# A change to a kernel

A Trainium2 kernel in Tile. Each change is traced through the code before it is run; then its result is given, and at the end why.

## The inputs

From the reference program:

~~~python
kernel_name = 'mk_xattn_seq_d2_seqx_r4_71e0de'
~~~

The reference program's inputs, by name, type and shape:

~~~text
x: float32 [1, 2048, 256]
ctx_1024: float32 [1, 1601, 256]
mask_1x1xSxS_ik0: int32 [1, 1, 2048, 2048]
L0_xattn_attn_qkv_w: float32 [256, 768]
L0_xattn_attn_qkv_b: float32 [768]
L0_xattn_attn_proj_w: float32 [256, 256]
L0_xattn_attn_proj_b: float32 [256]
L0_xattn_crs_qkv_w: float32 [256, 768]
L0_xattn_crs_qkv_b: float32 [768]
L0_xattn_crs_proj_w: float32 [256, 256]
L0_xattn_crs_proj_b: float32 [256]
L0_xattn_mlp_fc1_w: float32 [256, 1024]
L0_xattn_mlp_fc1_b: float32 [1024]
L0_xattn_mlp_fc2_w: float32 [1024, 256]
L0_xattn_mlp_fc2_b: float32 [256]
L0_xattn_ada_w: float32 [256, 2304]
L0_xattn_ada_b: float32 [2304]
L1_xattn_sa_qw: float32 [256, 256]
L1_xattn_sa_qb: float32 [256]
L1_xattn_sa_kw: float32 [256, 256]
L1_xattn_sa_kb: float32 [256]
L1_xattn_sa_vw: float32 [256, 256]
L1_xattn_sa_vb: float32 [256]
L1_xattn_sa_ow: float32 [256, 256]
L1_xattn_sa_ob: float32 [256]
L1_xattn_ca_qw: float32 [256, 256]
L1_xattn_ca_qb: float32 [256]
L1_xattn_ca_kw: float32 [256, 256]
L1_xattn_ca_kb: float32 [256]
L1_xattn_ca_vw: float32 [256, 256]
L1_xattn_ca_vb: float32 [256]
L1_xattn_ca_ow: float32 [256, 256]
L1_xattn_ca_ob: float32 [256]
L1_xattn_w1: float32 [256, 1024]
L1_xattn_b1: float32 [1024]
L1_xattn_w2: float32 [1024, 256]
L1_xattn_b2: float32 [256]
L1_xattn_g1: float32 [256]
L1_xattn_be1: float32 [256]
L1_xattn_g2: float32 [256]
L1_xattn_be2: float32 [256]
L1_xattn_g3: float32 [256]
L1_xattn_be3: float32 [256]
~~~

## The kernel

This version passes the check below.

~~~python
from contextlib import ExitStack
import numpy as np
import concourse.bass as bass
import concourse.tile as tile
from concourse import bacc, mybir
from concourse.bass_utils import run_bass_kernel_spmd
from concourse.masks import make_identity
from concourse._compat import with_exitstack
F32 = mybir.dt.float32
F32R = mybir.dt.float32r
BF16 = mybir.dt.bfloat16
I32 = mybir.dt.int32
AF = mybir.ActivationFunctionType
ALU = mybir.AluOpType
AX = mybir.AxisListType
PSUM = bass.MemoryType.PSUM
DRAM = bass.MemoryType.DRAM
P = 128
D = 256
H = 16
HD = 16
NG = 4
S = 2048
SC = 1601
DFF = 1024
BLK = 512
NB = S // BLK
TPB = BLK // P
SCALE = 0.25
MASKED = -float(2**32)
CLAMP = float(2**31)
PH = 32
ONE = HD
VW = HD + 1
VROW = H * VW + PH - VW
NP = H // 2
EB = 5
WB = 5
HB = 9
AHEAD = 4
QSLOT = (0, 0, 1, 1)
KSLOT = (0, 1, 0, 1)
@with_exitstack
def two_layers(ctx: ExitStack, tc: tile.TileContext, a: dict, out: bass.AP):
    nc = tc.nc
    def pool(name, bufs=1, **kw):
        return ctx.enter_context(tc.tile_pool(name=name, bufs=bufs, **kw))
    ctx.enter_context(tc.manual_schedule(engines={mybir.EngineType.PE}))
    sb = pool("sb")
    ps = pool("ps", space=PSUM)
    dr = pool("dr", space=DRAM)
    def big_ps(dtype=F32):
        return ps.tile([P, 2, BLK], dtype, tag="s", bufs=3, name="s_ps")
    small = [1]
    def one_ps(dtype=F32, n=None):
        n = small[0] if n is None else n
        return ps.tile([P, BLK], dtype, tag=f"m{n}", bufs=1, name=f"m{n}_ps")
    ident = sb.tile([P, P], F32, tag="ident", name="ident")
    make_identity(nc, ident)
    ident16 = sb.tile([P, P], BF16, tag="ident16", name="ident16")
    nc.vector.tensor_copy(ident16, ident)
    ones = sb.tile([P, 1], F32, tag="ones", name="ones")
    nc.gpsimd.memset(ones, 1.0)
    minus_half = sb.tile([P, TPB], F32, tag="minus_half", name="minus_half")
    nc.gpsimd.memset(minus_half, -0.5)
    identR = sb.tile([P, P], F32R, tag="identR", name="identR")
    nc.vector.tensor_copy(identR, ident)
    negpad = sb.tile([P, TPB, P], F32R, tag="negpad", name="negpad")
    zero = sb.tile([P, TPB, P], F32, tag="osb", bufs=2, name="zero")
    nc.gpsimd.memset(zero, 0.0)
    nc.vector.tensor_copy(negpad, zero)
    fold = sb.tile([P, 2, 4, HD], F32, tag="fold", name="fold")
    heads = ident.rearrange("p (j r) -> p j r", j=4)
    nc.vector.tensor_copy(fold[:, 0], heads[:, :, :HD])
    nc.vector.tensor_copy(fold[:, 1], heads[:, :, ONE : ONE + 1].to_broadcast([P, 4, HD]))
    sel = sb.tile([P, 2, P], F32R, tag="sel", name="sel")
    for i in range(2):
        col = sb.tile([P, 1], F32, tag=f"col{i}", name="col")
        v = ident.rearrange("p (c x) -> p c x", c=2)[:, :, 2 * i : 2 * i + 2]
        nc.vector.tensor_reduce(col, v, AX.XY, ALU.add)
        nc.vector.tensor_copy(sel[:, i, :], col.to_broadcast([P, P]))
    c2 = sb.tile([2, D], F32, tag="o", name="c2")
    nc.sync.dma_start(c2, a["ctx"][0:2, :])
    pre = sb.tile([P, 3, 9 * D], F32, tag="kT", name="pre")
    ada_w, mod = pre[:, :2, :], pre[:2, 2, :]
    nc.sync.dma_start(ada_w, a["ada_w"])
    ada_b = sb.tile([2, 9 * D], F32, tag="V", name="ada_b")
    nc.sync.dma_start(ada_b, a["ada_b"].partition_broadcast(2))
    def along(row, n=TPB, parts=P):
        return row.unsqueeze(1).to_broadcast([parts, n, D])
    def x_in(b):
        return a["x"][b * BLK : (b + 1) * BLK, :].rearrange("(t p) d -> p t d", p=P)
    def load_x(src, b):
        t = sb.tile([P, TPB, D], F32, tag="x", bufs=2, name="x")
        nc.sync.dma_start(t, x_in(b) if src is None else src[b])
        return t
    def store_x(dst, b, t):
        d = dst[b] = dr.tile([P, TPB, D], F32, tag="xs", bufs=2 * NB, name="x_dr")
        nc.sync.dma_start(d, t)
    cols = sb.tile([P, 48], F32, tag="cols", name="cols")
    nc.sync.dma_start(cols, a["cols"])
    qkb = sb.tile([P, 4, 2, 2], F32, tag="qkb", name="qkb")
    src = a["cols"][:, :32].rearrange("(c i r) (t w g) -> g i c r t w", c=2, i=2, t=4, w=2)
    for g in range(NG):
        for i in range(2):
            at = (2 * g + i) * HD
            for c in range(2):
                nc.sync.dma_start(qkb[at : at + HD, :, :, c], src[g, i, c, :HD])
    mod_dr = dr.tile([2, 9 * D], F32, tag="mod", name="mod_dr")
    def load_rows(first, n, gate=None):
        t = sb.tile([P, 3, D], F32, tag="rows", name="rows")
        nc.sync.dma_start(
            t[:, :n, :], a["rows"][:, first * D : (first + n) * D].partition_broadcast(P)
        )
        if gate is not None:
            at = (gate * 3 + 2) * D
            for h in range(2):
                nc.sync.dma_start(
                    t[:, 1 + h, :], mod_dr[h : h + 1, at : at + D].partition_broadcast(P)
                )
        return t
    def load_attn(n):
        w = a[f"w_attn{n}"]
        t = sb.tile([P, 2, 2, 2, P], F32, tag="q", bufs=3, name="w_qk")
        for k in range(2):
            raw = sb.tile([P, 2 * BLK], F32, tag="e", bufs=EB, name="w_raw")
            nc.sync.dma_start(raw, w[:, k * 2 * BLK : (k + 1) * 2 * BLK])
            src = raw.rearrange("p (w g c i r) -> p w c g i r", w=2, g=NG, c=2, i=2)
            for qk in range(2):
                for c in range(2):
                    nc.gpsimd.tensor_copy(
                        t[:, k, qk, c, :].rearrange("p (g i d) -> p g i d", g=NG, i=2),
                        src[:, qk, c, :, :, :HD],
                    )
        wvp = sb.tile([P, 2, 2, D], F32, tag="w_vp", name="w_vp")
        nc.sync.dma_start(wvp, w[:, 2048:].rearrange("p (w k c) -> p w k c", w=2, k=2))
        bv = sb.tile([P, D], F32, tag="bv", name="bv")
        nc.sync.dma_start(bv, a["rows"][:, n * D : (n + 1) * D].partition_broadcast(P))
        return t, (wvp[:, 0], bv), wvp[:, 1]
    def load_mlp(i):
        t = []
        for n in range(4):
            t.append(sb.tile([P, 1024], F32, tag="w_mlp", bufs=WB, name="w_mlp"))
            nc.sync.dma_start(t[n], a[f"w_mlp{i}"][:, n * 1024 : (n + 1) * 1024])
        return t[:2], [v.rearrange("p (f c) -> p f c", c=D) for v in t[2:]]
    sc2 = sb.tile([2, D], F32, tag="e", bufs=EB, name="sc2")
    nc.scalar.activation(sc2, c2, AF.Silu)
    m = one_ps()
    for k in range(2):
        nc.tensor.transpose(m[:, 2 * k : 2 * k + 2], sc2[:, k * P : (k + 1) * P], ident[:2, :2])
    cT = sb.tile([P, 2, 2], F32, tag="cT", name="cT")
    nc.vector.tensor_copy(cT.rearrange("p k t -> p (k t)"), m[:, :4])
    for n0 in range(0, 9 * D, BLK):
        n = min(BLK, 9 * D - n0)
        m = one_ps()
        for k in range(2):
            nc.tensor.matmul(
                m[:2, :n], lhsT=cT[:, k, :], rhs=ada_w[:, k, n0 : n0 + n], start=k == 0, stop=k == 1
            )
        nc.vector.tensor_tensor(mod[:, n0 : n0 + n], m[:2, :n], ada_b[:, n0 : n0 + n], ALU.add)
    nc.sync.dma_start(mod_dr, mod)
    m = one_ps()
    for w in range(3):
        for t in range(2):
            for k in range(2):
                i = (w * 2 + t) * 2 + k
                at = (w * 3 + t) * D + k * P
                nc.tensor.transpose(m[:, 2 * i : 2 * i + 2], mod[:, at : at + P], ident[:2, :2])
    modc = sb.tile([P, 3, 2, 2, 2], F32, tag="modc", name="modc")
    nc.vector.tensor_copy(modc.rearrange("p w t k h -> p (w t k h)"), m[:, :24])
    for w in range(3):
        v = modc[:, w, 1, :, :].rearrange("p k h -> p (k h)")
        nc.vector.tensor_scalar(v, v, 1.0, None, ALU.add)
    def stage(shape, dtype=F32, name="t"):
        return sb.tile(shape, dtype, tag="stage", bufs=3, name=name)
    def normalized(dst, src, eps):
        st = sb.tile([P, TPB, 6], F32, tag="bn", bufs=2, name="bn")
        mv = sb.tile([P, TPB, 2], F32, tag="mv", bufs=2, name="mv")
        for i in range(TPB):
            nc.vector.bn_stats(st[:, i, :], src[:, i, :])
            nc.vector.bn_aggr(mv[:, i, :], st[:, i, :])
        ve = sb.tile([P, TPB], F32, tag="ve", bufs=2, name="ve")
        nc.vector.tensor_scalar(ve, mv[:, :, 1], eps, None, ALU.add)
        rs = sb.tile([P, TPB], F32, tag="rs", bufs=2, name="rs")
        nc.gpsimd.tensor_tensor(rs, ve, minus_half, ALU.pow)
        for i in range(TPB):
            nc.vector.tensor_scalar(
                dst[:, i, :], src[:, i, :], mv[:, i, 0:1], rs[:, i : i + 1], ALU.subtract, ALU.mult
            )
    def transposed(src, n, evacuate):
        hT = sb.tile([P, 2, BLK], F32, tag="hT", bufs=2, name="hT")
        s = big_ps()
        for k in range(2):
            for i in range((n + P - 1) // P):
                r = min(P, n - i * P)
                nc.tensor.transpose(
                    s[:, k, i * P : i * P + r], src[:r, i, k * P : (k + 1) * P], ident[:r, :r]
                )
            evacuate(k, hT[:, k, :n], s[:, k, :n])
        return hT
    def evac_copy(k, dst, src):
        if k == 0:
            nc.scalar.copy(dst, src)
        else:
            nc.vector.tensor_copy(dst, src)
    def modulated(w, b, src):
        half = b // (NB // 2)
        xn = stage([P, TPB, D], name="xn")
        normalized(xn, load_x(src, b), 1e-6)
        def evac(k, dst, src):
            shift = modc[:, w, 0, k, half : half + 1]
            scale = modc[:, w, 1, k, half : half + 1]
            if k == 0:
                nc.scalar.activation(dst, src, AF.Identity, bias=shift, scale=scale)
            else:
                nc.vector.tensor_scalar(dst, src, scale, shift, ALU.mult, ALU.add)
        return transposed(xn, BLK, evac)
    def halves(wqk, t, w, hT, b, n):
        s = big_ps()
        for c in range(2):
            for k in range(2):
                nc.tensor.matmul(
                    s[:, c, :n], lhsT=wqk[:, k, w, c, :], rhs=hT[:, k, :n],
                    start=k == 0, stop=k == 1,
                )
        hi = stage([P, 2, BLK], F32R, name="hi")
        lo = stage([P, 2, BLK], F32R, name="lo")
        for c in range(2):
            bias = qkb[:, t, w, c : c + 1]
            nc.scalar.activation(hi[:, c, :n], s[:, c, :n], AF.Identity, bias=bias)
            nc.vector.scalar_tensor_tensor(
                lo[:, c, :n], s[:, c, :n], bias, hi[:, c, :n].bitcast(F32), ALU.add, ALU.subtract
            )
        d = dr.tile([2, 2, P, BLK], F32, tag="qh" if w == 0 else "kh", bufs=NB, name="qk_dr")
        for i, t in enumerate((hi, lo)):
            nc.sync.dma_start(
                d[i, :, :, :n].rearrange("c p t -> p c t"), t[:, :, :n].bitcast(F32)
            )
        return d
    def spread(dst, d, slots, p0, p1, n):
        for c in range(2):
            for i, half in enumerate(slots):
                at = 64 * c + HD * i
                nc.sync.dma_start(
                    dst[at : at + HD].bitcast(F32),
                    d[half, c, p0 * HD : p1 * HD, :n].rearrange("(q d) t -> d q t", d=HD),
                )
    def project_keys(wqk, wvb, t, kT, V, hT, b, n):
        wv, bv = wvb
        even = n + n % 2
        if n % 2:
            nc.vector.tensor_copy(hT[:, :, n : n + 1], hT[:, :, n - 1 : n])
        d = halves(wqk, t, 1, hT, b, even)
        spread(kT[:, :, b * BLK : b * BLK + even], d, KSLOT, 0, NP, even)
        s = big_ps().rearrange("p a (t d) -> p (a t) d", d=D)
        for i in range((n + P - 1) // P):
            r = min(P, n - i * P)
            for k in range(2):
                nc.tensor.matmul(
                    s[:r, i, :], lhsT=hT[:, k, i * P : i * P + r], rhs=wv[:, k, :],
                    start=k == 0, stop=k == 1,
                )
        for r, i0, i1 in ((P, 0, n // P), (n % P, n // P, n // P + 1)):
            if r and i1 > i0:
                dst = V[:r, b * TPB + i0 : b * TPB + i1, : H * VW]
                nc.vector.tensor_tensor(
                    dst.rearrange("p t (h d) -> p t h d", h=H)[:, :, :, :HD],
                    s[:r, i0:i1, :].rearrange("p t (h d) -> p t h d", h=H),
                    along(bv[:r], i1 - i0, r).rearrange("p t (h d) -> p t h d", h=H),
                    ALU.add,
                )
    def attention(wp, kT, V, queries, keys, finish, masked=False):
        if masked:
            m = one_ps()
            for kt in range(S // P):
                nc.tensor.matmul(
                    m[:1, :VROW], lhsT=ones, rhs=V[:, kt, :],
                    start=kt == 0, stop=kt == S // P - 1,
                )
            vsum = sb.tile([1, VROW], F32, tag="vsum", name="vsum")
            nc.scalar.copy(vsum, m[:1, :VROW])
        block: list = [{} for _ in range(NB)]
        def mask_rows(b, qt):
            t = sb.tile([P, S], BF16, tag="w_mlp", bufs=WB, name="bias")
            block[b].setdefault("bias", []).append(t)
            for i in range(2):
                raw = stage([P, S // 2], I32, name="raw")
                q0 = b * BLK + qt * P
                nc.sync.dma_start(raw, a["mask"][q0 : q0 + P, i * (S // 2) : (i + 1) * (S // 2)])
                nc.gpsimd.tensor_scalar(
                    t[:, i * (S // 2) : (i + 1) * (S // 2)], raw, 0.0, MASKED, ALU.is_equal, ALU.mult
                )
        def mask_columns(b, kt):
            if kt % 2 == 0:
                t = sb.tile([P, 2, BLK], BF16, tag="hidden", bufs=HB, name="biasT")
                block[b].setdefault("biasT", []).append(t)
            m = one_ps(BF16)
            for qt in range(TPB):
                nc.tensor.transpose(
                    m[:, qt * P : (qt + 1) * P],
                    block[b]["bias"][qt][:, kt * P : (kt + 1) * P],
                    ident16,
                )
            nc.scalar.copy(block[b]["biasT"][kt // 2][:, kt % 2, :], m)
        def load_queries(u):
            u["q"] = sb.tile([P, 2, BLK], F32R, tag="q", bufs=3, name="q")
            spread(u["q"], queries[u["b"]], QSLOT, 2 * u["g"], 2 * u["g"] + 2, BLK)
        def maxima(u):
            b, g = u["b"], u["g"]
            k0, nk = keys(b)
            nk += nk % 2
            chunks = [(c, min(BLK, nk - c)) for c in range(0, nk, BLK)]
            u["chunks"] = len(chunks)
            def pair(qt, n, i):
                if "pm" not in u:
                    u["pm"] = sb.tile(
                        [P, TPB, 2, 2, len(chunks)], F32, tag="pm", bufs=2, name="pm"
                    )
                if masked and n == 0 and i == 0:
                    if g == 0 and b == 0:
                        mask_rows(b, qt)
                    if g == NG - 1 and b + 1 < NB:
                        mask_rows(b + 1, qt)
                c, nn = chunks[n]
                s = big_ps()
                for h in range(2):
                    nc.tensor.matmul(
                        s[:, h, :nn],
                        lhsT=u["q"][64 * h : 64 * h + 64, i, qt * P : (qt + 1) * P],
                        rhs=kT[64 * h : 64 * h + 64, 2 * g + i, k0 + c : k0 + c + nn],
                        start=True, stop=True,
                    )
                if masked:
                    for h in range(2):
                        nc.vector.tensor_tensor_reduce(
                            out=s[:, h, :], in0=s[:, h, :],
                            in1=block[b]["bias"][qt][:, c : c + nn],
                            scale=1.0, scalar=-3.0e38, op0=ALU.add, op1=ALU.max,
                            accum_out=u["pm"][:, qt, h, i, n : n + 1],
                        )
                else:
                    nc.vector.tensor_reduce(
                        u["pm"][:, qt, :, i, n], s[:, :, :nn], AX.X, ALU.max
                    )
            return [
                lambda qt=qt, n=n, i=i: pair(qt, n, i)
                for qt in range(TPB) for n in range(len(chunks)) for i in range(2)
            ]
        def negated(u):
            neg = sb.tile([P, TPB, 2, 2], F32, tag="neg", bufs=2, name="neg")
            nc.vector.tensor_reduce(
                neg.rearrange("p t c i -> p (t c i)"),
                u["pm"].rearrange("p t c i n -> p (t c i) n"), AX.X, ALU.max, negate=True,
            )
            if masked:
                if u["g"] == 0:
                    flag = sb.tile([P, TPB], F32, tag="flag", bufs=2, name="flag")
                    nc.vector.tensor_scalar(flag, neg[:, :, 0, 0], CLAMP, None, ALU.is_gt)
                    block[u["b"]]["flag"] = flag
                nc.vector.tensor_scalar(neg, neg, CLAMP, None, ALU.min)
            v = negpad.rearrange("p t (c x) -> p t c x", c=2)
            nc.vector.tensor_copy(v[:, :, :, 0:3:2], neg)
            nc.vector.tensor_tensor(
                v[:, :, :, 1:4:2], neg, v[:, :, :, 0:3:2].bitcast(F32), ALU.subtract
            )
        def as_rows(u):
            m = one_ps()
            for qt in range(TPB):
                nc.tensor.matmul(
                    m[:, qt * P : (qt + 1) * P], lhsT=negpad[:, qt, :], rhs=identR,
                    start=True, stop=True,
                )
            u["nm"] = sb.tile([P, BLK], F32R, tag="nm", bufs=2, name="nm")
            nc.scalar.copy(u["nm"], m)
        def rows_of_none(b):
            m = one_ps()
            for qt in range(TPB):
                nc.tensor.matmul(
                    m[:1, qt * P : (qt + 1) * P], lhsT=block[b]["flag"][:, qt : qt + 1],
                    rhs=ident, start=True, stop=True,
                )
            block[b]["none"] = sb.tile([1, BLK], F32, tag="none", name="none")
            nc.vector.tensor_copy(block[b]["none"], m[:1, :])
        def weights_of(u):
            b, g = u["b"], u["g"]
            k0, nk = keys(b)
            u["tiles"] = tiles = [(c // P, min(P, nk - c)) for c in range(0, nk, P)]
            u["e"] = {}
            def pair(kt, r, i):
                if masked and g == 0 and i == 0:
                    for k in ([0, 1, 2] if kt == 0 else [kt + 2]):
                        if k < S // P:
                            mask_columns(b, k)
                s = big_ps()
                at = k0 + kt * P
                for h in range(2):
                    nc.tensor.matmul(
                        s[:r, h, :],
                        lhsT=kT[64 * h : 64 * h + 64, 2 * g + i, at : at + r],
                        rhs=u["q"][64 * h : 64 * h + 64, i, :],
                        start=True, stop=False,
                    )
                for h in range(2):
                    nc.tensor.matmul(
                        s[:r, h, :],
                        lhsT=sel[64 * h : 64 * h + 64, i, :r],
                        rhs=u["nm"][64 * h : 64 * h + 64, :],
                        start=False, stop=not masked,
                    )
                if masked:
                    for h in range(2):
                        nc.tensor.matmul(
                            s[:, h, :], lhsT=ident16, rhs=block[b]["biasT"][kt // 2][:, kt % 2, :],
                            start=False, stop=True,
                        )
                e = u["e"][kt, i] = sb.tile([P, 2, BLK], F32, tag="e", bufs=EB, name="e")
                nc.scalar.activation(e[:r], s[:r], AF.Exp, scale=SCALE)
            return [lambda kt=kt, r=r, i=i: pair(kt, r, i) for kt, r in tiles for i in range(2)]
        def values_of(u):
            b, g = u["b"], u["g"]
            k0, _ = keys(b)
            tiles = u["tiles"]
            def add(kt, r, cut):
                if kt == 0:
                    u["av"] = one_ps(n=u["i"] % 2)
                last = kt == tiles[-1][0]
                for j in range(4):
                    e = u["e"][kt, j % 2]
                    h = NG * g + j
                    nc.tensor.matmul(
                        u["av"][PH * j : PH * (j + 1), cut],
                        lhsT=V[:r, k0 // P + kt, h * VW : h * VW + PH],
                        rhs=e[:r, j // 2, cut],
                        start=kt == 0,
                        stop=last and not masked,
                    )
                    if last and masked:
                        nc.tensor.matmul(
                            u["av"][PH * j : PH * (j + 1), :],
                            lhsT=vsum[:, h * VW : h * VW + PH],
                            rhs=block[b]["none"],
                            start=False, stop=True,
                        )
            steps: list = []
            for kt, r in tiles:
                if kt in (0, tiles[-1][0]):
                    steps += [lambda kt=kt, r=r: add(kt, r, slice(0, BLK)), None]
                else:
                    for hf in range(2):
                        cut = slice(hf * (BLK // 2), (hf + 1) * (BLK // 2))
                        steps.append(lambda kt=kt, r=r, cut=cut: add(kt, r, cut))
            return steps
        def copy_sums(u):
            u["sums"] = sb.tile([P, BLK], F32, tag="osb", bufs=2, name="osb")
            nc.scalar.copy(u["sums"], u["av"])
        def divide(u):
            b, g = u["b"], u["g"]
            if g == 0:
                block[b]["oT"] = sb.tile([P, 2, BLK], F32, tag="hT", bufs=2, name="oT")
            m = one_ps()
            nc.tensor.matmul(
                m, lhsT=fold.rearrange("p w j d -> p (w j d)"), rhs=u["sums"], start=True, stop=True
            )
            rd = sb.tile([P // 2, BLK], F32, tag="osb", bufs=2, name="rd")
            nc.vector.reciprocal(rd, m[P // 2 :, :])
            at = (g % 2) * (P // 2)
            nc.vector.tensor_tensor(
                block[b]["oT"][at : at + P // 2, g // 2, :], m[: P // 2, :], rd, ALU.mult
            )
        def project(b, n):
            y = one_ps().rearrange("p (t d) -> p t d", d=D)
            for q2 in range(2):
                qt = 2 * n + q2
                for k in range(2):
                    nc.tensor.matmul(
                        y[:, q2, :], lhsT=block[b]["oT"][:, k, qt * P : (qt + 1) * P],
                        rhs=wp[:, k, :], start=k == 0, stop=k == 1,
                    )
            finish(b, n, y, block[b])
        units = [{"b": b, "g": g, "i": b * NG + g} for b in range(NB) for g in range(NG)]
        todo = [(u, f) for u in units for f in maxima(u)]
        todo.reverse()
        later: list = []
        def take_maxima():
            if not todo:
                return
            u, f = todo.pop()
            f()
            if not todo or todo[-1][0] is not u:
                negated(u)
                later.append([3, lambda: as_rows(u)])
                if masked and u["g"] == 0:
                    later.append([12, lambda: rows_of_none(u["b"])])
        def tick():
            due = [x for x in later if x[0] <= 0]
            later[:] = [[n - 1, f] for n, f in later if n > 0]
            for _, f in due:
                f()
        load_queries(units[0])
        load_queries(units[1])
        first = len(maxima(units[0]))
        for n in range(first + AHEAD):
            small[0] = 1
            take_maxima()
            tick()
        pending: list = []
        for u in units:
            i = u["i"]
            small[0] = i % 2
            if i + 2 < len(units):
                load_queries(units[i + 2])
            second = weights_of(u)
            n1 = len(maxima(units[min(i + 1, len(units) - 1)]))
            n2 = len(second)
            for s2 in range(n2):
                if s2 == 3:
                    pending += values_of(u)
                for _ in range(n1 * (s2 + 1) // n2 - n1 * s2 // n2):
                    take_maxima()
                f = pending.pop(0) if pending else None
                if f:
                    f()
                second[s2]()
                tick()
                if s2 == 2:
                    small[0] = (i + 1) % 2
                if s2 == 2 and i:
                    w = units[i - 1]
                    copy_sums(w)
                    later.append([1, lambda w=w: divide(w)])
                    if w["g"] == NG - 1:
                        later += [[4, lambda w=w: project(w["b"], 0)], [6, lambda w=w: project(w["b"], 1)]]
        small[0] = len(units) % 2
        for f in pending:
            if f:
                f()
        w = units[-1]
        copy_sums(w)
        divide(w)
        for n in range(2):
            project(w["b"], n)
    def key_tiles():
        kT = sb.tile([P, NP, S], F32R, tag="kT", name="kT")
        V = sb.tile([P, S // P, VROW], F32, tag="V", name="V")
        nc.gpsimd.memset(V, 1.0)
        return kT, V
    def gated(rows, w, src, dst):
        def finish(b, n, y, v):
            if n == 0:
                v["x"], v["t"] = load_x(src, b), stage([P, TPB, D])
            t = v["t"][:, 2 * n : 2 * n + 2, :]
            nc.vector.tensor_tensor(t, y, along(rows[:, 0, :], 2), ALU.add)
            nc.gpsimd.tensor_tensor(t, t, along(rows[:, 1 + b // (NB // 2), :], 2), ALU.mult)
            nc.gpsimd.tensor_tensor(t, v["x"][:, 2 * n : 2 * n + 2, :], t, ALU.add)
            if n == 1:
                store_x(dst, b, v["t"])
        return finish
    def post_normed(rows, src, dst):
        def finish(b, n, y, v):
            if n == 0:
                v["x"], v["t"] = load_x(src, b), stage([P, TPB, D])
            t = v["t"]
            th = t[:, 2 * n : 2 * n + 2, :]
            nc.vector.tensor_tensor(th, y, along(rows[:, 0, :], 2), ALU.add)
            nc.gpsimd.tensor_tensor(th, th, v["x"][:, 2 * n : 2 * n + 2, :], ALU.add)
            if n == 1:
                normalized(t, t, 1e-5)
                nc.gpsimd.tensor_tensor(t, t, along(rows[:, 1, :]), ALU.mult)
                nc.gpsimd.tensor_tensor(t, t, along(rows[:, 2, :]), ALU.add)
                if dst is None:
                    nc.sync.dma_start(
                        out[b * BLK : (b + 1) * BLK, :].rearrange("(t p) d -> p t d", p=P), t
                    )
                else:
                    store_x(dst, b, t)
        return finish
    def mlp(weights, ci, func, source, finish):
        w1, w2 = weights
        for b in range(NB):
            hT = source(b)
            hid = []
            for f2 in range(DFF // P // 2):
                s = big_ps()
                for ff in range(2):
                    f = 2 * f2 + ff
                    hid.append(sb.tile([P, BLK], F32, tag="hidden", bufs=HB, name="hid"))
                    for k in range(2):
                        nc.tensor.matmul(
                            s[:, ff, :], lhsT=w1[k][:, f * P : (f + 1) * P], rhs=hT[:, k, :],
                            start=k == 0, stop=k == 1,
                        )
                    nc.scalar.activation(
                        hid[f], s[:, ff, :], func, bias=cols[:, ci + f : ci + f + 1]
                    )
            v: dict = {}
            y = big_ps()
            for n in range(2):
                yv = y[:, n, :].rearrange("p (c d) -> p c d", d=D)
                for q2 in range(2):
                    qt = 2 * n + q2
                    for f in range(DFF // P):
                        nc.tensor.matmul(
                            yv[:, q2, :], lhsT=hid[f][:, qt * P : (qt + 1) * P],
                            rhs=w2[f // 4][:, f % 4, :],
                            start=f == 0, stop=f == DFF // P - 1,
                        )
                finish(b, n, yv, v)
    half_keys = S // 2
    xs: list = [[None] * NB for _ in range(6)]
    for w in range(2):
        wqk, wv, wp = load_attn(w)
        rows = load_rows(4 + w, 1, gate=w)
        if not w:
            mlp0 = load_mlp(0)
        kT, V = key_tiles()
        queries = []
        for b in range(NB):
            hT = modulated(w, b, xs[0] if w else None)
            project_keys(wqk, wv, w, kT, V, hT, b, BLK)
            queries.append(halves(wqk, w, 0, hT, b, BLK))
        def keys(b, w=w):
            half = b // (NB // 2)
            return ((1 - half) if w else half) * half_keys, half_keys
        attention(wp, kT, V, queries, keys, gated(rows, w, None, xs[w]))
    rows = load_rows(6, 1, gate=2)
    mlp(
        mlp0, 32, AF.Gelu_apprx_tanh, lambda b: modulated(2, b, xs[1]),
        gated(rows, 2, xs[1], xs[2]),
    )
    wqk, wv, wp = load_attn(2)
    rows = load_rows(7, 3)
    kT, V = key_tiles()
    queries = []
    for b in range(NB):
        hT = transposed(load_x(xs[2], b), BLK, evac_copy)
        project_keys(wqk, wv, 2, kT, V, hT, b, BLK)
        queries.append(halves(wqk, 2, 0, hT, b, BLK))
    attention(
        wp, kT, V, queries, lambda b: (0, S), post_normed(rows, xs[2], xs[3]), masked=True
    )
    mlp1 = load_mlp(1)
    wqk, wv, wp = load_attn(3)
    rows = load_rows(10, 3)
    kT, V = key_tiles()
    for b in range(NB):
        n = min(BLK, SC - b * BLK)
        c = stage([P, TPB, D], name="c")
        full = n // P
        if full:
            nc.sync.dma_start(
                c[:, :full, :],
                a["ctx"][b * BLK : b * BLK + full * P, :].rearrange("(t p) d -> p t d", p=P),
            )
        if n % P:
            nc.sync.dma_start(c[: n % P, full, :], a["ctx"][b * BLK + full * P : b * BLK + n, :])
        hT = transposed(c, n, evac_copy)
        project_keys(wqk, wv, 3, kT, V, hT, b, n)
    queries = []
    for b in range(NB):
        hT = transposed(load_x(xs[3], b), BLK, evac_copy)
        queries.append(halves(wqk, 3, 0, hT, b, BLK))
    attention(wp, kT, V, queries, lambda b: (0, SC), post_normed(rows, xs[3], xs[4]))
    rows = load_rows(13, 3)
    mlp(
        mlp1, 40, AF.Relu, lambda b: transposed(load_x(xs[4], b), BLK, evac_copy),
        post_normed(rows, xs[4], None),
    )
def _padded(w):
    w = np.asarray(w)
    t = np.zeros((*w.shape[:-1], NG, 4, PH), w.dtype)
    t[..., :HD] = w.reshape(*w.shape[:-1], NG, 4, HD)
    return t.reshape(*w.shape[:-1], NG, P)
def _by_partition(w):
    w = np.asarray(w)
    w = w.reshape(w.shape[0] // P, P, -1)
    return np.ascontiguousarray(w.transpose(1, 0, 2)).reshape(P, -1)
def _attn_weights(q, k, v, p):
    qk = np.stack([_padded(q), _padded(k)], axis=1)
    return np.concatenate([_by_partition(qk), _by_partition(v), _by_partition(p)], axis=1)
def _attn_cols(q, k):
    k = _padded(k).reshape(NG, 4, PH)
    k[:, :, ONE] = 1.0
    return np.concatenate([_padded(q).T, k.reshape(NG, P).T], axis=1)
def kernel(**inputs):
    i = {k: np.asarray(v) for k, v in inputs.items()}
    attn = []
    for name in ("attn", "crs"):
        w, b = i[f"L0_xattn_{name}_qkv_w"], i[f"L0_xattn_{name}_qkv_b"]
        attn.append(
            {
                **{c: (w[:, n * D : (n + 1) * D], b[n * D : (n + 1) * D]) for n, c in enumerate("qkv")},
                "o": (i[f"L0_xattn_{name}_proj_w"], i[f"L0_xattn_{name}_proj_b"]),
            }
        )
    for name in ("sa", "ca"):
        attn.append({c: (i[f"L1_xattn_{name}_{c}w"], i[f"L1_xattn_{name}_{c}b"]) for c in "qkvo"})
    cols = [_attn_cols(t["q"][1], t["k"][1]) for t in attn]
    cols += [i["L0_xattn_mlp_fc1_b"].reshape(-1, P).T, i["L1_xattn_b1"].reshape(-1, P).T]
    rows = [
        *(t["v"][1] for t in attn),
        attn[0]["o"][1], attn[1]["o"][1], i["L0_xattn_mlp_fc2_b"],
        attn[2]["o"][1], i["L1_xattn_g1"], i["L1_xattn_be1"],
        attn[3]["o"][1], i["L1_xattn_g2"], i["L1_xattn_be2"],
        i["L1_xattn_b2"], i["L1_xattn_g3"], i["L1_xattn_be3"],
    ]
    arrays = {
        "x": i["x"].reshape(S, D),
        "ctx": i["ctx_1024"].reshape(SC, D),
        "mask": i["mask_1x1xSxS_ik0"].reshape(S, S),
        "ada_w": _by_partition(i["L0_xattn_ada_w"]).reshape(P, 2, 9 * D),
        "ada_b": i["L0_xattn_ada_b"].reshape(1, -1),
        "cols": np.concatenate(cols, axis=1),
        "rows": np.concatenate(rows).reshape(1, -1),
        "w_mlp0": np.concatenate(
            [_by_partition(i["L0_xattn_mlp_fc1_w"]), _by_partition(i["L0_xattn_mlp_fc2_w"])], axis=1
        ),
        "w_mlp1": np.concatenate([_by_partition(i["L1_xattn_w1"]), _by_partition(i["L1_xattn_w2"])], axis=1),
    }
    for n, t in enumerate(attn):
        arrays[f"w_attn{n}"] = _attn_weights(*(t[c][0] for c in "qkvo"))
    nc = bacc.Bacc("TRN2", target_bir_lowering=False, num_devices=1)
    fed, args = {}, {}
    for name, v in arrays.items():
        v = np.ascontiguousarray(v)
        fed[f"in_{name}"] = v
        args[name] = nc.dram_tensor(
            f"in_{name}", v.shape, mybir.dt.from_np(v.dtype), kind="ExternalInput"
        ).ap()
    out = nc.dram_tensor("out", (S, D), F32, kind="ExternalOutput").ap()
    with tile.TileContext(nc) as tc:
        two_layers(tc, args, out)
    r = run_bass_kernel_spmd(nc, [fed], core_ids=[0])
    return r.results[0]["out"].reshape(1, S, D)
~~~

## The check

Each version is built for the chip and then run in the instruction-level simulator with its race detector on. The run must end, and the outputs must be finite and agree with the reference within bounds. A version can fail by a data race, a semaphore race, a deadlock, NaN or inf, wrong values, a read of memory that it has not written, or a refusal by the build. The simulator fills memory that was never written with NaN and refuses most reads of bytes that still belong to an earlier tile. Tile gives a tile its slot at its first write; tiles of one tag take their slots in the order in which the code first writes them, while other ready work may be reordered; a deadlock over slots is found when the kernel is built. The race detector takes semaphore waits and drains, with what follows from them, as order. Queue order serves between TensorE's matmuls and transposes, except in the row-tile case below; on another engine it does not order a compute instruction's write after an earlier compute instruction's read, whatever the distance. It also counts as data races, when nothing orders them, two engines on one PSUM bank and 32-partition quadrant, reads included; two matmuls from different row tiles of one tiling mode into one bank and quadrant; and two Pool instructions in which different Q7 cores both read or both write the same 16 partitions, the cores being counted from each operand's start partition. A wait on an engine's compute instruction covers its earlier compute instructions. Most reads of SBUF or PSUM bytes last written under another tensor's name are refused, padding included.

## Change 1, to the kernel above

~~~diff
--- before.py
+++ after.py
@@ -45,7 +45,8 @@
     nc = tc.nc
     def pool(name, bufs=1, **kw):
         return ctx.enter_context(tc.tile_pool(name=name, bufs=bufs, **kw))
-    ctx.enter_context(tc.manual_schedule(engines={mybir.EngineType.PE}))
+    order = {mybir.EngineType.PE, mybir.EngineType.DVE, mybir.EngineType.Activation}
+    ctx.enter_context(tc.manual_schedule(engines=order))
     sb = pool("sb")
     ps = pool("ps", space=PSUM)
     dr = pool("dr", space=DRAM)
@@ -69,10 +70,6 @@
     zero = sb.tile([P, TPB, P], F32, tag="osb", bufs=2, name="zero")
     nc.gpsimd.memset(zero, 0.0)
     nc.vector.tensor_copy(negpad, zero)
-    fold = sb.tile([P, 2, 4, HD], F32, tag="fold", name="fold")
-    heads = ident.rearrange("p (j r) -> p j r", j=4)
-    nc.vector.tensor_copy(fold[:, 0], heads[:, :, :HD])
-    nc.vector.tensor_copy(fold[:, 1], heads[:, :, ONE : ONE + 1].to_broadcast([P, 4, HD]))
     sel = sb.tile([P, 2, P], F32R, tag="sel", name="sel")
     for i in range(2):
         col = sb.tile([P, 1], F32, tag=f"col{i}", name="col")
@@ -173,20 +170,25 @@
         nc.vector.tensor_scalar(v, v, 1.0, None, ALU.add)
     def stage(shape, dtype=F32, name="t"):
         return sb.tile(shape, dtype, tag="stage", bufs=3, name=name)
-    def normalized(dst, src, eps):
-        st = sb.tile([P, TPB, 6], F32, tag="bn", bufs=2, name="bn")
+    def normalizing(dst, src, eps):
         mv = sb.tile([P, TPB, 2], F32, tag="mv", bufs=2, name="mv")
-        for i in range(TPB):
-            nc.vector.bn_stats(st[:, i, :], src[:, i, :])
-            nc.vector.bn_aggr(mv[:, i, :], st[:, i, :])
-        ve = sb.tile([P, TPB], F32, tag="ve", bufs=2, name="ve")
-        nc.vector.tensor_scalar(ve, mv[:, :, 1], eps, None, ALU.add)
         rs = sb.tile([P, TPB], F32, tag="rs", bufs=2, name="rs")
-        nc.gpsimd.tensor_tensor(rs, ve, minus_half, ALU.pow)
-        for i in range(TPB):
-            nc.vector.tensor_scalar(
-                dst[:, i, :], src[:, i, :], mv[:, i, 0:1], rs[:, i : i + 1], ALU.subtract, ALU.mult
-            )
+        def measured():
+            st = sb.tile([P, TPB, 6], F32, tag="bn", bufs=2, name="bn")
+            for i in range(TPB):
+                nc.vector.bn_stats(st[:, i, :], src[:, i, :])
+            for i in range(TPB):
+                nc.vector.bn_aggr(mv[:, i, :], st[:, i, :])
+            ve = sb.tile([P, TPB], F32, tag="ve", bufs=2, name="ve")
+            nc.vector.tensor_scalar(ve, mv[:, :, 1], eps, None, ALU.add)
+            nc.gpsimd.tensor_tensor(rs, ve, minus_half, ALU.pow)
+        def scaled():
+            for i in range(TPB):
+                nc.vector.tensor_scalar(
+                    dst[:, i, :], src[:, i, :], mv[:, i, 0:1], rs[:, i : i + 1],
+                    ALU.subtract, ALU.mult,
+                )
+        return measured, scaled
     def transposed(src, n, evacuate):
         hT = sb.tile([P, 2, BLK], F32, tag="hT", bufs=2, name="hT")
         s = big_ps()
@@ -206,7 +208,8 @@
     def modulated(w, b, src):
         half = b // (NB // 2)
         xn = stage([P, TPB, D], name="xn")
-        normalized(xn, load_x(src, b), 1e-6)
+        for f in normalizing(xn, load_x(src, b), 1e-6):
+            f()
         def evac(k, dst, src):
             shift = modc[:, w, 0, k, half : half + 1]
             scale = modc[:, w, 1, k, half : half + 1]
@@ -308,9 +311,11 @@
         def maxima(u):
             b, g = u["b"], u["g"]
             k0, nk = keys(b)
+            n = -(-nk // BLK)
+            size = -(-nk // n)
+            size += size % 2
             nk += nk % 2
-            chunks = [(c, min(BLK, nk - c)) for c in range(0, nk, BLK)]
-            u["chunks"] = len(chunks)
+            chunks = [(c, min(size, nk - c)) for c in range(0, nk, size)]
             def pair(qt, n, i):
                 if "pm" not in u:
                     u["pm"] = sb.tile(
@@ -408,11 +413,14 @@
                         start=False, stop=not masked,
                     )
                 if masked:
-                    for h in range(2):
-                        nc.tensor.matmul(
-                            s[:, h, :], lhsT=ident16, rhs=block[b]["biasT"][kt // 2][:, kt % 2, :],
-                            start=False, stop=True,
-                        )
+                    bias = block[b]["biasT"][kt // 2][:, kt % 2, :]
+                    for n in range(2):
+                        for h in range(2):
+                            at = 64 * ((h + n) % 2)
+                            nc.tensor.matmul(
+                                s[:, h, :], lhsT=ident16[at : at + 64, :],
+                                rhs=bias[at : at + 64, :], start=False, stop=n == 1,
+                            )
                 e = u["e"][kt, i] = sb.tile([P, 2, BLK], F32, tag="e", bufs=EB, name="e")
                 nc.scalar.activation(e[:r], s[:r], AF.Exp, scale=SCALE)
             return [lambda kt=kt, r=r, i=i: pair(kt, r, i) for kt, r in tiles for i in range(2)]
@@ -451,22 +459,35 @@
                         steps.append(lambda kt=kt, r=r, cut=cut: add(kt, r, cut))
             return steps
         def copy_sums(u):
-            u["sums"] = sb.tile([P, BLK], F32, tag="osb", bufs=2, name="osb")
-            nc.scalar.copy(u["sums"], u["av"])
-        def divide(u):
             b, g = u["b"], u["g"]
             if g == 0:
                 block[b]["oT"] = sb.tile([P, 2, BLK], F32, tag="hT", bufs=2, name="oT")
-            m = one_ps()
-            nc.tensor.matmul(
-                m, lhsT=fold.rearrange("p w j d -> p (w j d)"), rhs=u["sums"], start=True, stop=True
+            sums = sb.tile([P, BLK], F32, tag="osb", bufs=2, name="osb")
+            nc.scalar.copy(sums, u["av"])
+            u["weights"] = sb.tile([P, 4 * BLK // P], F32, tag="rd", bufs=4, name="weights")
+            for j in range(4):
+                nc.sync.dma_start(
+                    u["weights"][PH * j : PH * (j + 1), :], sums[PH * j + ONE : PH * j + ONE + 1, :]
+                )
+            for j in range(4):
+                at = (g % 2) * (P // 2) + HD * j
+                nc.sync.dma_start(
+                    block[b]["oT"][at : at + HD, g // 2, :], sums[PH * j : PH * j + HD, :]
+                )
+        def invert(u):
+            rd = sb.tile([P, 4 * BLK // P], F32, tag="rd", bufs=4, name="rd")
+            nc.vector.reciprocal(rd, u["weights"])
+            d = dr.tile([4, BLK], F32, tag="rd", bufs=4, name="rd_dr")
+            nc.sync.dma_start(d.rearrange("j (p c) -> (j p) c", p=PH), rd)
+            b, g = u["b"], u["g"]
+            rows = sb.tile([P, BLK], F32, tag="osb", bufs=2, name="rd_rows")
+            at = (g % 2) * (P // 2)
+            nc.sync.dma_start(
+                rows[at : at + P // 2, :],
+                d.unsqueeze(1).to_broadcast([4, HD, BLK]),
             )
-            rd = sb.tile([P // 2, BLK], F32, tag="osb", bufs=2, name="rd")
-            nc.vector.reciprocal(rd, m[P // 2 :, :])
-            at = (g % 2) * (P // 2)
-            nc.vector.tensor_tensor(
-                block[b]["oT"][at : at + P // 2, g // 2, :], m[: P // 2, :], rd, ALU.mult
-            )
+            v = block[b]["oT"][at : at + P // 2, g // 2, :]
+            nc.gpsimd.tensor_tensor(v, v, rows[at : at + P // 2, :], ALU.mult)
         def project(b, n):
             y = one_ps().rearrange("p (t d) -> p t d", d=D)
             for q2 in range(2):
@@ -476,7 +497,7 @@
                         y[:, q2, :], lhsT=block[b]["oT"][:, k, qt * P : (qt + 1) * P],
                         rhs=wp[:, k, :], start=k == 0, stop=k == 1,
                     )
-            finish(b, n, y, block[b])
+            return finish(b, n, y, block[b])
         units = [{"b": b, "g": g, "i": b * NG + g} for b in range(NB) for g in range(NG)]
         todo = [(u, f) for u in units for f in maxima(u)]
         todo.reverse()
@@ -491,6 +512,8 @@
                 later.append([3, lambda: as_rows(u)])
                 if masked and u["g"] == 0:
                     later.append([12, lambda: rows_of_none(u["b"])])
+        def finishing(b, n):
+            later.extend([1 + 2 * i, f] for i, f in enumerate(project(b, n)))
         def tick():
             due = [x for x in later if x[0] <= 0]
             later[:] = [[n - 1, f] for n, f in later if n > 0]
@@ -527,18 +550,20 @@
                 if s2 == 2 and i:
                     w = units[i - 1]
                     copy_sums(w)
-                    later.append([1, lambda w=w: divide(w)])
+                    later.append([3, lambda w=w: invert(w)])
                     if w["g"] == NG - 1:
-                        later += [[4, lambda w=w: project(w["b"], 0)], [6, lambda w=w: project(w["b"], 1)]]
+                        for n in range(2):
+                            later.append([8 + 2 * n, lambda w=w, n=n: finishing(w["b"], n)])
         small[0] = len(units) % 2
         for f in pending:
             if f:
                 f()
         w = units[-1]
         copy_sums(w)
-        divide(w)
+        invert(w)
         for n in range(2):
-            project(w["b"], n)
+            for f in project(w["b"], n):
+                f()
     def key_tiles():
         kT = sb.tile([P, NP, S], F32R, tag="kT", name="kT")
         V = sb.tile([P, S // P, VROW], F32, tag="V", name="V")
@@ -554,6 +579,7 @@
             nc.gpsimd.tensor_tensor(t, v["x"][:, 2 * n : 2 * n + 2, :], t, ALU.add)
             if n == 1:
                 store_x(dst, b, v["t"])
+            return []
         return finish
     def post_normed(rows, src, dst):
         def finish(b, n, y, v):
@@ -563,8 +589,11 @@
             th = t[:, 2 * n : 2 * n + 2, :]
             nc.vector.tensor_tensor(th, y, along(rows[:, 0, :], 2), ALU.add)
             nc.gpsimd.tensor_tensor(th, th, v["x"][:, 2 * n : 2 * n + 2, :], ALU.add)
-            if n == 1:
-                normalized(t, t, 1e-5)
+            if n == 0:
+                return []
+            measured, scaled = normalizing(t, t, 1e-5)
+            def rest():
+                scaled()
                 nc.gpsimd.tensor_tensor(t, t, along(rows[:, 1, :]), ALU.mult)
                 nc.gpsimd.tensor_tensor(t, t, along(rows[:, 2, :]), ALU.add)
                 if dst is None:
@@ -573,11 +602,13 @@
                     )
                 else:
                     store_x(dst, b, t)
+            return [measured, rest]
         return finish
     def mlp(weights, ci, func, source, finish):
         w1, w2 = weights
+        hTs = [source(0)]
         for b in range(NB):
-            hT = source(b)
+            hT = hTs[b]
             hid = []
             for f2 in range(DFF // P // 2):
                 s = big_ps()
@@ -592,8 +623,11 @@
                     nc.scalar.activation(
                         hid[f], s[:, ff, :], func, bias=cols[:, ci + f : ci + f + 1]
                     )
+            if b + 1 < NB:
+                hTs.append(source(b + 1))
             v: dict = {}
             y = big_ps()
+            left: list = []
             for n in range(2):
                 yv = y[:, n, :].rearrange("p (c d) -> p c d", d=D)
                 for q2 in range(2):
@@ -604,7 +638,9 @@
                             rhs=w2[f // 4][:, f % 4, :],
                             start=f == 0, stop=f == DFF // P - 1,
                         )
-                finish(b, n, yv, v)
+                left += finish(b, n, yv, v)
+            for f in left:
+                f()
     half_keys = S // 2
     xs: list = [[None] * NB for _ in range(6)]
     for w in range(2):
~~~

### Trace

1. Hunks, in order.
- `manual_schedule` now covers PE, DVE and ACT.
- `fold` and its two DVE copies are removed.
- `normalized` becomes `measured`/`scaled`; tags `mv`, `rs`, `bn`, `ve` (2 bufs).
- `modulated` calls both parts at once.
- `maxima`: equal chunk sizes.
- Masked bias matmul split into 64-row halves over the two banks of `s`.
- `copy_sums`/`invert`: new SBUF tag `rd` (4 bufs), DRAM tag `rd`, `rd_rows` in `osb`, DMAs into `oT`, a Pool multiply.
- `project` and `finish` return deferred steps; `finishing`; delays 3, 8, 10.
- `mlp` calls `source(b + 1)` before the second GEMM; tags `hT`, `x`, `stage`, `s`.

2. Chunks. nk=1024: n=2, size=512. nk=2048: n=4, size 512, so the masked `s[:, h, :]` still matches `nn`. nk=1601: n=4, size 401→402, nk=1602; chunks (0,402), (402,402), (804,402), (1206,396), ending at 1602. Keys are written up to 1536+66=1602. All sizes are even. The local `n` is shadowed by the parameter of `pair` and by the comprehension. Closed.

3. Bias matmuls. `at = 64 * ((h + n) % 2)` gives four matmuls:
- n=0,h=0: rows 0-63, bank 0.
- n=0,h=1: rows 64-127, bank 1.
- n=1,h=0: rows 64-127, bank 0.
- n=1,h=1: rows 0-63, bank 1.

`lhsT=ident16[at : at + 64, :]` has 128 columns and `s[:, h, :]` spans all 128 partitions, so each matmul writes all four quadrants. The sum of the two halves is the full bias, so the arithmetic is right.

4. Do two row tiles of one tiling mode write one bank and quadrant? In the old code bank h received the `kT` and `sel` matmuls only from row tile `64 * h`, plus one K=128 matmul of another mode. Now bank 0 gets the K=64, 128-column `sel` matmul from row 0, the bias from row 0, then the bias from row 64. Bank 1 gets rows 64, 64, then 0. All of these are 64×128 tiles. The Trainium skill, "PSUM — Partial Sum Buffer", states that different row tiles may not access one bank at the same time and that software must synchronise them; the collision was measured as error 1004. Under Tile two TensorE instructions get queue order only. The check says queue order does not serve across row tiles.

5. Is there a wait between n=0,h=0 and n=1,h=0? The n=1 matmuls read the other half of `bias`, written by the single `nc.scalar.copy(block[b]["biasT"][kt // 2][:, kt % 2, :], m)`. The n=0 matmuls already waited on that copy. `ident16` dates from the start. No PE semaphore wait or drain lies among the four. One intervening matmul is only distance. This is a data race on PSUM. It is first met in the masked attention (third attention), unit 0, kt=0, i=0, on every schedule.

6. Does anything stop the build earlier? New DMAs first.
- `weights[32j:32j+32, :]` is [32,16] from `sums[32j+16, :]`, [1,512]: 512 elements on each side, and query q = 16p+c. Whether the builder accepts this split of one partition's row over 32 partitions is not shown by the printed lines.
- `d.rearrange("j (p c) -> (j p) c", p=PH)` is [128,16] and inverts that map.
- The broadcast `[4, HD, BLK]` into [64,512] repeats the source only, which is allowed. Row 16j+r gets the reciprocal of head j.
- `oT[at+16j : +16]` gets `sums[32j : 32j+16]`, the same layout that `fold` gave.
- `av` rows 32j+16 hold the ones column of V, as before.

7. Pool multiply: `v` and `rows[at : at + 64]` are both in SBUF with the same start partition, 0 or 64, and the output equals `v`. Consecutive multiplies use different g, so at=0 then at=64: disjoint partitions. With cores counted from the start partition, core 0 serves partitions 0-15 in one and 64-79 in the other. Could an at=64 operand meet another Pool access to the same 16 partitions under another core? `oT` and `rd_rows` are otherwise touched by DMA and PE only, and g=1 and g=3 both use at=64; but the Pool operations in `finish` start at partition 0 and cover the same partitions under other cores. Only the written half of `rows` is read. Likely closed.

8. Slots of `osb` (2). Write order: sums_0, rows_0, sums_1, rows_1. sums_1 needs sums_0 released, that is its eight DMAs done. rows_1 needs the multiply of unit 0. Both come earlier in the code. `rd` (4): weights_i, rd_i alternate and are released by the reciprocal and the store to `d`. No cycle.

9. `hT` (2) in attention. oT_b is first written in unit 4b+1 and last read by project(b,1) in unit 4b+4. oT_{b+1} is written in unit 4b+5. Fine.

10. Timing of `later`. An entry [n] appended at s2=2 fires at the tick of s2=3+n: invert at 6, finishing at 11 and 13. n2 is 16, 32 or 26, so all fire inside the unit. During the tick at 13, `finishing` appends [1] and [3], firing at 15 and 17. For `gated` the lists are empty. For `post_normed` n2 is at least 26, so 17 is reached. The last block runs directly. Nothing is dropped.

11. Bank m in 16-step units. After s2=2, small=(i+1)%2. `maxima` gives n1=16 with AHEAD 4, so `negated` falls at s2=11 and `as_rows` at about 14. The order in that bank is y (11), y (13), as_rows (14). Each is released by a DVE add or ACT copy issued right after it. `values_of` is queued at s2=3 and its first add pops at s2=4 of the loop or thereabouts, after `copy_sums` of unit i-2 long since freed that bank. With DVE and ACT in program order, every reader follows its writer in the code.

12. `mv`/`rs` in `normalizing` are declared early and written in `measured`; one normalisation is open at a time in attention. In mlp0, `modulated` completes both parts before `finish`. `measured` runs after the Pool add that writes `th`, a tracked dependency.

13. `mlp` with lookahead.
- `x` (2), write order: S0, S1, F0, S2, F1, ... S_b is released after its normalisation or transposes. F0 takes the slot of S0, S2 that of S1, F1 that of F0, whose readers are in finish(0). No cycle.
- `stage` (3): xn0, xn1, t0, xn2, t1; xn2 takes xn0's slot, and t1 takes xn1's. Fine.
- `hT` (2): hT_{b+1} takes the slot of hT_{b-1}, finished in the previous block.
- `s` (3): four hidden tiles, one transpose tile, `y`; each is evacuated by instructions earlier in program order.
- `hidden` (9): hid of b+1 waits on the second GEMM of b, earlier on PE.

14. Space: `rd` adds 4×64 B, `fold` frees 512 B. Negligible.

15. Weighing. The slot orders show no deadlock and the values are consistent. A refusal of the reshaping DMA in step 6 is possible but not shown. The cross-row-tile writes into one bank in steps 4-5 occur on every schedule with no wait between them. The forecast is a data race on PSUM in the masked attention.

Verdict before the run: it fails with a data race (chance of passing: 14 in 100).

### Result

The version failed with a data race.

~~~text
PsumBankConflict: PSUM bank conflict (core 0): PE WRITE(s_ps_10742) and the earlier PE WRITE(s_ps_10742) both use PSUM bank 5, partitions 0-31, and nothing orders them: the earlier instruction is PE instruction #5716 and engine PE is only synchronized with PE instructions through #5702. PSUM collision: two Tensor Engine matmuls from different row tiles (stationary operands at SBUF partitions 0 and 64, tiling mode 64x128) write the same PSUM bank quadrant (partitions 0-127 and 0-127) without ordering. The PE array runs different row tiles of one tiling mode concurrently; on trn2 this is NRT error 1004 (PSUM_COLLISION) at 4 or more fp32 columns per matmul and silently wrong sums at 1-2 columns.
Prior Instruction I-10747 :  PE Matmult out=[dt.float32@s_ps_10742_set:[[1024, 128], [1, 512]]] in=[dt.bfloat16@biasT_10722_set:[[1024, 64], [1, 512]], dt.bfloat16@ident16_70_set:[[128, 64], [1, 128]]] start_tensor_calc=False stop_tensor_calc=False tile_size=(64, 128) tile_position=(0, 0) ldweights=False 
Current Instruction I-10749 :  PE Matmult out=[dt.float32@s_ps_10742_set:[[1024, 128], [1, 512]]] in=[dt.bfloat16@biasT_10722_set+65536:[[1024, 64], [1, 512]], dt.bfloat16@ident16_70_set+8192:[[128, 64], [1, 128]]] start_tensor_calc=False stop_tensor_calc=True tile_size=(64, 128) tile_position=(64, 0) ldweights=False 
~~~

## Trying a fix

Steps 4 and 5 found it: I-10747 and I-10749 are the bias matmuls for h=0 at n=0 and n=1, from row tiles 0 and 64 into bank 5 of s_ps_10742. PE #5716 has synchronized only through #5702. Each bank needs both halves, so one K=128 matmul is required.

~~~diff
--- before.py
+++ after.py
@@ -415,11 +415,8 @@
                 if masked:
                     bias = block[b]["biasT"][kt // 2][:, kt % 2, :]
-                    for n in range(2):
-                        for h in range(2):
-                            at = 64 * ((h + n) % 2)
-                            nc.tensor.matmul(
-                                s[:, h, :], lhsT=ident16[at : at + 64, :],
-                                rhs=bias[at : at + 64, :], start=False, stop=n == 1,
-                            )
+                    for h in range(2):
+                        nc.tensor.matmul(
+                            s[:, h, :], lhsT=ident16, rhs=bias, start=False, stop=True,
+                        )
                 e = u["e"][kt, i] = sb.tile([P, 2, BLK], F32, tag="e", bufs=EB, name="e")
                 nc.scalar.activation(e[:r], s[:r], AF.Exp, scale=SCALE)
~~~

Bank h again receives row tile 64 * h from the kT and sel matmuls, then one full 128-row bias matmul, the sequence that the passing kernel used. The bias sum is unchanged and no slot or space is added. What remains is whatever the early stop hid, among it the deferred post_normed steps, the 402-key chunks of the last attention, and the lookahead in the second mlp. Their slot orders and bounds check out, so passing is likely. Chance of passing: 87 in 100.

The patched version passed the check.

The run confirms that one K=128 bias matmul per bank closes the fault and that no second fault lay behind it; it was not run on a chip. It cures. It gives up the change's 64-row split and keeps the rest of the change. "PE #5716 has synchronized" misreads: #5716 is the earlier instruction. "one K=128 matmul is required" is too strong: a wait between the halves would also order them.

## Why change 1 failed

The deciding rule stands in the message and in the Trainium skill, "PSUM — Partial Sum Buffer": row tiles of one tiling mode run concurrently, so queue order does not separate their writes into one bank and quadrant. Before the change the 64-row `kT` and `sel` matmuls wrote `s[:r, h, :]` only from rows `64 * h`. A chip would be harmed: both sources give error 1004 at 4 or more fp32 columns, and these outputs have 512 (not run on a chip).

The trace in hindsight. Steps 3-5 decided it. Step 11's "pops at s2=4 of the loop or thereabouts" is off by one. `values_of` gives n2 steps; n2-3 of them pop from s2=3 on, and the last three, ending in the `None`, pop at s2=0, 1 and 2 of the next unit. `pending` is therefore empty when s2=3 begins, and the first add pops at s2=3. The verdict did not rest on this.

Step 6's doubt about the [1,512] to [32,16] DMA is settled: the build accepted it, and the patched version keeps it.

To carry over. When a matmul is split over row tiles, here into 64-row halves, list the PSUM bank and quadrants each row tile writes. Two row tiles of one tiling mode into one bank and quadrant need a wait or a drain between them; interleaving a matmul to another bank does not order them.
